# A change to a kernel

A Trainium2 kernel in Tile for eight cores. Each change is traced through the code before it is run; then its result is given, and at the end why.

## The inputs

From the reference program:

~~~python
kernel_name = 'mk_prb_d1_jaxref_r4_54702a'
~~~

The reference program's inputs, by name, type and shape, before any split over the cores:

~~~text
L0_attn_x: bfloat16 [2, 1024, 512]
L0_attn_wq: bfloat16 [512, 512]
L0_attn_bq: bfloat16 [512]
L0_attn_wk: bfloat16 [512, 512]
L0_attn_bk: bfloat16 [512]
L0_attn_wv: bfloat16 [512, 512]
L0_attn_bv: bfloat16 [512]
L0_attn_wo: bfloat16 [512, 512]
L0_attn_bo: bfloat16 [512]
L0_ffn_W_router: bfloat16 [512, 8]
L0_ffn_W_gate: bfloat16 [512, 1376]
L0_ffn_W_up: bfloat16 [512, 1376]
L0_ffn_W_down: bfloat16 [1376, 512]
L0_ffn_sA_gate: bfloat16 [512, 8]
L0_ffn_sB_gate: bfloat16 [8, 1376]
L0_ffn_sA_up: bfloat16 [512, 8]
L0_ffn_sB_up: bfloat16 [8, 1376]
L0_ffn_sA_down: bfloat16 [1376, 8]
L0_ffn_sB_down: bfloat16 [8, 512]
L0_ffn_A_gate: bfloat16 [8, 512, 8]
L0_ffn_B_gate: bfloat16 [8, 8, 1376]
L0_ffn_A_up: bfloat16 [8, 512, 8]
L0_ffn_B_up: bfloat16 [8, 8, 1376]
L0_ffn_A_down: bfloat16 [8, 1376, 8]
L0_ffn_B_down: bfloat16 [8, 8, 512]
L0_ffn_expert_bias: bfloat16 [8]
~~~

## The kernel

This version passes the check below.

~~~python
import concourse.bass as bass
import concourse.tile as tile
from concourse import mybir
from concourse.masks import make_identity
from concourse.libnrt import (
    PhysicalAddress,
    get_dma_mask_from_physical,
    logical_to_physical_core_id,
)
BF = mybir.dt.bfloat16
F32 = mybir.dt.float32
ALU = mybir.AluOpType
ACTF = mybir.ActivationFunctionType
AX = mybir.AxisListType
D = 512
H = 16
DFF = 1376
FM = 1280
FT = DFF - FM
BLK = [(0, 256, 2), (256, 512, 4), (768, 608, 4)]
TILES = [(b, slice(j, 128 * n, n), 128) for b, (_, _, n) in enumerate(BLK) for j in range(n)] + [(2, slice(512, 608), FT)]
NT = len(TILES)
OFF = [0, 2, 6]
PAIRS = [(0, 1), (2, 3), (4, 5), (6, 7), (8, 9), (10,)]
T = 2
E8 = 8
def input_shard_spec():
    sq = (("core_a", "core_b"), "hbm")
    return {
        "L0_attn_x": ("core_a", ("core_b", "hbm"), None),
        "L0_attn_wq": sq,
        "L0_attn_wk": sq,
        "L0_attn_wv": sq,
        "L0_attn_wo": sq,
    }
def kernel(tc, ins, outs):
    nc = tc.nc
    a = lambda n: ins["L0_attn_" + n]
    f = lambda n: ins["L0_ffn_" + n]
    out = outs[0]
    groups = [list(range(8))]
    with (
        tc.tile_pool(name="w", bufs=1) as wp,
        tc.tile_pool(name="s", bufs=1) as sp,
        tc.tile_pool(name="tmp", bufs=2) as tp,
        tc.tile_pool(name="ps", bufs=1, space=bass.MemoryType.PSUM) as pp,
    ):
        def bank(shape, dtype, tag, bufs):
            return pp.tile(shape, dtype, tag=tag, name=tag, bufs=bufs)
        def cols(k):
            return slice(256 * (k // 2) + k % 2, 256 * (k // 2) + 256, 2)
        with tc.manual_schedule():
            body(nc, tc, wp, sp, tp, bank, cols, a, f, out, groups)
def body(nc, tc, wp, sp, tp, bank, cols, a, f, out, groups):
    ones = sp.tile([128, 256], BF, name="ones")
    nc.vector.memset(ones[:], 1.0)
    ident = sp.tile([128, 128], BF, name="ident")
    make_identity(nc, ident[:])
    eps = sp.tile([128, 1], F32, name="eps")
    nc.vector.memset(eps[:], 1e-5)
    expo = sp.tile([128, 1], F32, name="expo")
    sd = sp.tile([128, T], F32, name="sd")
    mask = sp.tile([128, 128], BF, name="mask")
    nc.vector.memset(mask[:], 0.0)
    for q in range(4):
        nc.vector.memset(mask[32 * q : 32 * q + 32, 32 * q : 32 * q + 32], 1.0)
    wsel = sp.tile([128, T, 9], F32, name="wsel")
    nc.vector.memset(wsel[:, :, 0:1], 0.125)
    lans = sp.tile([128, T, 4, 32], BF, name="lans")
    nc.vector.memset(lans[:], 0.0)
    pid = nc.vector.partition_id()
    va_sb = sp.tile([128, T, 4, 130], BF, name="va_sb")
    nc.vector.memset(va_sb[:, :, :, 128:130], 1.0)
    x_sb = sp.tile([128, T, D], BF, name="x_sb")
    x_v = a("x")[:, :, :].rearrange("b (p t) d -> p (b t) d", t=T)
    nc.sync.dma_start(out=x_sb[:, 0, :], in_=x_v[:, 0, :])
    nc.scalar.dma_start(out=x_sb[:, 1, :], in_=x_v[:, 1, :])
    nc.scalar.activation(expo[:], eps[:], ACTF.Sqrt)
    ws_sb = wp.tile([128, 4, 256], BF, name="ws_sb")
    def load_ws(i):
        nc.sync.dma_start(out=ws_sb[:, i, :], in_=a(("wk", "wv", "wq", "wo")[i])[:, :])
    def load_row(name):
        t = wp.tile([1, D], BF, name=name + "_row")
        nc.gpsimd.dma_start(out=t[:], in_=a(name)[:].rearrange("(o c) -> o c", o=1))
        return t
    A_raw = wp.tile([128, 18, 4, 8], BF, name="A_raw")
    def load_a(i, nm):
        for h in range(2):
            nc.sync.dma_start(
                out=A_raw[:, 8 * i : 8 * i + 8, 2 * h : 2 * h + 2, :].rearrange("p e k r -> p e (k r)"),
                in_=f("A_" + nm)[:, 256 * h : 256 * h + 256, :].rearrange("e (p k) r -> p e (k r)", k=2),
            )
        nc.sync.dma_start(
            out=A_raw[:, 16 + i, :, :].rearrange("p (h k) r -> p h (k r)", h=2),
            in_=f("sA_" + nm)[:, :].rearrange("(h p k) r -> p h (k r)", h=2, k=2),
        )
    W_sb = {}
    for nm in ("gate", "up"):
        W_sb[nm] = [wp.tile([128, 4, c], BF, name=f"W_{nm}{b}") for b, (_, c, _) in enumerate(BLK)]
    def load_w(b, nm, eng):
        base, c, _ = BLK[b]
        for h in range(2):
            eng.dma_start(
                out=W_sb[nm][b][:, 2 * h : 2 * h + 2, :],
                in_=f("W_" + nm)[256 * h : 256 * h + 256, base : base + c].rearrange("(p k) f -> p k f", k=2),
            )
    Bx = wp.tile([128, DFF], BF, name="Bx")
    Bs = wp.tile([128, DFF], BF, name="Bs")
    load_ws(0)
    load_ws(1)
    load_w(0, "up", nc.gpsimd)
    load_w(0, "gate", nc.sync)
    load_ws(2)
    eb_sb = wp.tile([128, E8], BF, name="eb_sb")
    wall = [wp.tile([128, 8, 256], BF, name=f"wall{i}") for i in range(4)]
    first = tc.collective(replica_groups=groups, shared_outs=[w[:] for w in wall[0:3]], sems=3)
    cc = first.__enter__()
    wr_sb = wp.tile([128, 4, E8], BF, name="wr_sb")
    nc.gpsimd.dma_start(
        out=wr_sb[:].rearrange("p (h k) e -> p h (k e)", h=2),
        in_=f("W_router")[:, :].rearrange("(h p k) e -> p h (k e)", h=2, k=2),
    )
    bk_row = load_row("bk")
    cc.wait_entry_barrier(synchronizes=[w[:] for w in wall[0:3]])
    load_ws(3)
    nc.sync.dma_start(out=eb_sb[:], in_=f("expert_bias")[:].rearrange("(o c) -> o c", o=1).to_broadcast([128, E8]))
    warm = bank([128, 256], F32, "g", 2)
    for i in range(10):
        nc.tensor.matmul(warm[:], lhsT=ones[:, 0:128], rhs=ones[:], start=True, stop=True)
    st = sp.tile([128, T, 6], F32, name="st")
    mv = sp.tile([128, T, 2], F32, name="mv")
    rstd = sp.tile([128, T], F32, name="rstd")
    nrstd = sp.tile([128, T], F32, name="nrstd")
    nmean = sp.tile([128, T], F32, name="nmean")
    xn = sp.tile([128, T, D], BF, name="xn")
    xT = sp.tile([128, 4, T, 128], BF, name="xT")
    xnT = sp.tile([128, 4, T, 128], BF, name="xnT")
    def transpose_x(src, t, tag):
        ps = bank([128, 4, 128], BF, tag, 2)
        for k in range(4):
            nc.tensor.transpose(ps[:, k, :], src[:, t, cols(k)], ident[:])
        return ps
    wsT = [wp.tile([128, 2, 128], BF, name=f"wsT{i}") for i in range(4)]
    def transpose_ws(i):
        ps = bank([128, 2, 128], BF, "tr", 2)
        for kk in range(2):
            nc.tensor.transpose(ps[:, kk, :], ws_sb[:, i, kk::2], ident[:])
        return ps
    def share(cc, i, sem):
        return cc.remote_dma_broadcast_einops(
            wall[i][:], wsT[i][:].rearrange("p k c -> p (k c)"), remote_sem=sem, repeat="R p c -> S p R c"
        )
    wv4 = [w[:].rearrange("p (j h) (k c) -> p j h k c", h=2, k=2) for w in wall]
    def sq_rhs(i, k):
        return wv4[i][:, :, k // 2, k % 2, :]
    def sq_lhsT(i, k, j):
        return wv4[i][:, j, k // 2, k % 2, :]
    for t in range(T):
        nc.vector.bn_stats(st[:, t, :], x_sb[:, t, :])
        nc.vector.bn_aggr(mv[:, t, :], st[:, t, :])
    def xn_of(t):
        nc.vector.reciprocal(rstd[:, t : t + 1], sd[:, t : t + 1])
        nc.vector.tensor_scalar(
            xn[:, t, :], x_sb[:, t, :], mv[:, t, 0:1], rstd[:, t : t + 1], ALU.subtract, ALU.mult
        )
    nc.scalar.activation(sd[:, 0:1], mv[:, 0, 1:2], ACTF.Sqrt, bias=eps[:])
    def gu_bank(nm):
        return bank([128, 2, 256], F32, "g" if nm == "gate" else "u", 2)
    def gu_mm(nm, i, ps, s_, first):
        for jx, j in enumerate(PAIRS[i]):
            b, cs_, rows = TILES[j]
            for k in range(4):
                nc.tensor.matmul(
                    ps[0:rows, jx, s_],
                    lhsT=W_sb[nm][b][:, k, cs_],
                    rhs=xnT[:, k, :, :].rearrange("p t c -> p (t c)")[:, s_],
                    start=(first and jx == 0 and k == 0),
                    stop=False,
                )
    def gu_main(nm, i):
        ps = gu_bank(nm)
        gu_mm(nm, i, ps, slice(0, 256), True)
        return ps
    H0, H1 = slice(0, 128), slice(128, 256)
    xps = [transpose_x(x_sb, 0, "misc")]
    wps = transpose_ws(0)
    nc.scalar.copy(wsT[0][:], wps[:])
    nc.scalar.activation(sd[:, 1:2], mv[:, 1, 1:2], ACTF.Sqrt, bias=eps[:])
    xn_of(0)
    xn_of(1)
    xps.append(transpose_x(x_sb, 1, "misc"))
    wps = transpose_ws(1)
    nc.scalar.copy(wsT[1][:], wps[:])
    ps = transpose_x(xn, 0, "u")
    nc.scalar.copy(xnT[:, :, 0, :], ps[:])
    wps = transpose_ws(2)
    nc.scalar.copy(wsT[2][:], wps[:])
    G, U = {}, {}
    U[0] = gu_bank("up")
    gu_mm("up", 0, U[0], H0, True)
    ps = transpose_x(xn, 1, "tr")
    nc.vector.tensor_copy(xnT[:, :, 1, :], ps[:])
    nc.scalar.copy(xT[:, :, 0, :], xps[0][:])
    nc.vector.tensor_copy(xT[:, :, 1, :], xps[1][:])
    nc.scalar.activation(expo[:], eps[:], ACTF.Exp)
    G[0] = gu_bank("gate")
    gu_mm("gate", 0, G[0], H0, True)
    gu_mm("up", 0, U[0], H1, False)
    rl = bank([128, 3, E8], F32, "misc", 2)
    for k in range(4):
        nc.tensor.matmul(rl[:, 2, :], lhsT=ones[:, 0:128], rhs=wr_sb[:, k, :], start=(k == 0), stop=(k == 3))
    for t in range(T):
        for k in range(4):
            nc.tensor.matmul(rl[:, t, :], lhsT=xT[:, k, t, :], rhs=wr_sb[:, k, :], start=(k == 0), stop=(k == 3))
    gu_mm("gate", 0, G[0], H1, False)
    incs = [share(cc, i, cc.sems[i]) for i in range(2)]
    bq_sb = wp.tile([128, 4], BF, name="bq_sb")
    with nc.allow_non_contiguous_dma(reason="bias column"):
        nc.gpsimd.dma_start(out=bq_sb[:], in_=a("bq")[:].rearrange("(j p) -> p j", p=128))
    incs.append(share(cc, 2, cc.sems[2]))
    nc.gpsimd.memset(A_raw[0:1, 0, 0, 0:1], 0.0)
    load_a(0, "gate")
    load_a(1, "up")
    for i in range(3):
        cc.wait_inc(cc.sems[i], incs[i], acquire=[wall[i][:]])
    first.__exit__(None, None, None)
    load_w(1, "gate", nc.sync)
    load_w(1, "up", nc.sync)
    for i, nm in enumerate(("gate", "up")):
        nc.sync.dma_start(out=Bx[64 * i : 64 * i + 64, :], in_=f("B_" + nm)[:, :, :].rearrange("e r f -> (e r) f"))
        for q in range(2):
            r0 = 64 * i + 32 * q
            nc.sync.dma_start(out=Bs[r0 : r0 + 8, :], in_=f("sB_" + nm)[:, :])
    load_w(2, "gate", nc.sync)
    load_w(2, "up", nc.sync)
    bv_c = wp.tile([128, 4, 32], BF, name="bv_c")
    for q in range(4):
        src = a("bv")[:].rearrange("(o j q e) -> o q j e", o=1, q=4, e=32)[:, q, :, :]
        nc.sync.dma_start(out=bv_c[32 * q : 32 * q + 32, :, :], in_=src.to_broadcast([32, 4, 32]))
    nc.vector.tensor_scalar(nmean[:], mv[:, :, 0], -1.0, None, ALU.mult)
    nc.vector.tensor_scalar(nrstd[:], rstd[:], -1.0, None, ALU.mult)
    cs = sp.tile([128, E8], F32, name="cs")
    nc.vector.tensor_copy(cs[:], rl[:, 2, :])
    lg = sp.tile([128, T, E8], F32, name="lg")
    ex = sp.tile([128, T, E8], F32, name="ex")
    for t in range(T):
        nc.vector.scalar_tensor_tensor(lg[:, t, :], cs[:], nmean[:, t : t + 1], rl[:, t, :], ALU.mult, ALU.add)
    for t in range(T):
        nc.vector.tensor_scalar(lg[:, t, :], lg[:, t, :], nrstd[:, t : t + 1], 80.0, ALU.mult, ALU.min)
    nc.scalar.activation(ex[:], lg[:], ACTF.Exp)
    sc = sp.tile([128, T, E8], F32, name="sc")
    nc.vector.tensor_scalar(ex[:], ex[:], 1.0, None, ALU.add)
    nc.vector.reciprocal(sc[:], ex[:])
    bi = sp.tile([128, T, E8], F32, name="bi")
    nc.vector.tensor_tensor(bi[:], sc[:], eb_sb[:].unsqueeze(1).to_broadcast([128, T, E8]), ALU.add)
    m8 = sp.tile([128, T, 8], F32, name="m8")
    rp = sp.tile([128, T, 8], F32, name="rp")
    for t in range(T):
        nc.vector.max(m8[:, t, :], bi[:, t, :])
    nc.vector.memset(m8[:, :, 2:8], -3.0e38)
    for t in range(T):
        nc.vector.match_replace(rp[:, t, :], m8[:, t, :], bi[:, t, :], 3.0e38)
    sel = sp.tile([128, T, E8], F32, name="sel")
    nc.vector.tensor_tensor(sel[:], rp[:], bi[:], ALU.not_equal)
    nc.vector.tensor_tensor(sel[:], sel[:], sc[:], ALU.mult)
    sm = sp.tile([128, T], F32, name="sm")
    nc.vector.tensor_reduce(sm[:], sel[:], AX.X, ALU.add)
    nc.vector.tensor_scalar(sm[:], sm[:], 1e-8, 8.0, ALU.add, ALU.mult)
    rs = sp.tile([128, T], F32, name="rs")
    nc.vector.reciprocal(rs[:], sm[:])
    nc.vector.tensor_tensor(
        wsel[:, :, 1:9], sel[:], rs[:].unsqueeze(2).to_broadcast([128, T, E8]), ALU.mult
    )
    wps = transpose_ws(3)
    nc.scalar.copy(wsT[3][:], wps[:])
    kk_sb = sp.tile([128, T, D], BF, name="kk_sb")
    kps = []
    for t in range(T):
        kp = bank([128, D], F32, "g" if t == 0 else "tr", 2)
        nc.tensor.matmul(kp[:], lhsT=ones[0:1, 0:128], rhs=bk_row[:], start=True, stop=False)
        kps.append(kp)
    for t in range(T):
        kp = kps[t]
        for k in range(4):
            nc.tensor.matmul(kp[:], lhsT=xnT[:, k, t, :], rhs=sq_rhs(0, k), start=False, stop=(k == 3))
        r = tp.tile([128, D], F32, name="kr")
        e = tp.tile([128, D], F32, name="ke")
        nc.scalar.activation(r[:], kp[:], ACTF.Relu, scale=-1.0)
        nc.scalar.activation(e[:], r[:], ACTF.Exp, scale=-1.0)
        nc.vector.scalar_tensor_tensor(kk_sb[:, t, :], kp[:], 1.0, e[:], ALU.add, ALU.max)
    for t in range(T):
        vp = bank([128, 4, 128], F32, "u" if t == 0 else "misc", 2)
        for k in range(4):
            nc.tensor.matmul(vp[:], lhsT=xnT[:, k, t, :], rhs=sq_rhs(1, k), start=(k == 0), stop=(k == 3))
        nc.scalar.copy(va_sb[:, t, :, 0:128], vp[:])
    bqn = sp.tile([128, 4], F32, name="bqn")
    bqp = sp.tile([128, 4], F32, name="bqp")
    nc.vector.tensor_scalar(bqn[:], bq_sb[:], -1.0, None, ALU.mult)
    nc.vector.tensor_scalar(bqp[:], bq_sb[:], 1.0, None, ALU.add)
    qT = sp.tile([128, 4, T * 128], BF, name="qT")
    def q_mm(jj):
        qp = bank([128, 2, 256], F32, "tr", 2)
        for j in range(2):
            jb = jj * 2 + j
            for k in range(4):
                nc.tensor.matmul(
                    qp[:, j, :], lhsT=sq_lhsT(2, k, jb), rhs=xnT[:, k, :, :], start=(k == 0), stop=(k == 3)
                )
        return qp
    def q_elu(jj, qp):
        r = tp.tile([128, 2, 256], F32, name="kr")
        e = tp.tile([128, 2, 256], F32, name="ke")
        for j in range(2):
            nc.scalar.activation(r[:, j, :], qp[:, j, :], ACTF.Relu, scale=-1.0, bias=bqn[:, 2 * jj + j : 2 * jj + j + 1])
        nc.scalar.activation(e[:], r[:], ACTF.Exp, scale=-1.0)
        for j in range(2):
            jb = jj * 2 + j
            nc.vector.scalar_tensor_tensor(
                qT[:, jb, :], qp[:, j, :], bqp[:, jb : jb + 1], e[:, j, :], ALU.add, ALU.max
            )
    kv_my = sp.tile([128, 4, 33], BF, name="kv_my")
    kv_all = sp.tile([128, 8, 4 * 33], BF, name="kv_all")
    DB = BLK + [(FM, FT, 1)]
    wd_sb = [wp.tile([min(128, c), n, D], BF, name=f"wd{b}") for b, (_, c, n) in enumerate(DB)]
    q0 = q_mm(0)
    lap = bank([128, T, 144], F32, "misc", 2)
    for t in range(T):
        for k in range(4):
            nc.tensor.matmul(
                lap[:, t, :], lhsT=xnT[:, k, t, :], rhs=A_raw[:, :, k, :], start=(t == 0 and k == 0), stop=(t == 1 and k == 3)
            )
    lan = sp.tile([128, T, 128], BF, name="lan")
    for t in range(T):
        nc.vector.tensor_tensor(
            lan[:, t, :].rearrange("p (g e r) -> p g e r", g=2, e=8),
            lap[:, t, 0:128].rearrange("p (g e r) -> p g e r", g=2, e=8),
            wsel[:, t, 1:9].unsqueeze(1).unsqueeze(3).to_broadcast([128, 2, 8, 8]),
            ALU.mult,
        )
        nc.scalar.activation(
            lans[:, t, :, 0:8].rearrange("p (g a) r -> p g a r", g=2),
            lap[:, t, 128:144].rearrange("p (g r) -> p g r", g=2).unsqueeze(2).to_broadcast([128, 2, 2, 8]),
            ACTF.Copy,
            scale=0.125,
        )
    for jj in range(2):
        kvp = bank([128, 2, 130], F32, "misc", 2)
        for j in range(2):
            jb = jj * 2 + j
            for t in range(T):
                nc.tensor.matmul(
                    kvp[:, j, :],
                    lhsT=kk_sb[:, t, jb * 128 : jb * 128 + 128],
                    rhs=va_sb[:, t, jb, :],
                    start=(t == 0),
                    stop=(t == T - 1),
                )
        copy = nc.vector.tensor_copy if jj == 0 else nc.scalar.copy
        for q in range(4):
            s = slice(32 * q, 32 * q + 32)
            copy(kv_my[s, 2 * jj : 2 * jj + 2, 0:32], kvp[s, :, 32 * q : 32 * q + 32])
        copy(kv_my[:, 2 * jj : 2 * jj + 2, 32:33], kvp[:, :, 128:129])
    q_elu(0, q0)
    G[1] = gu_main("gate", 1)
    lat = bank([128, 2, T, 128], BF, "tr", 2)
    for t in range(T):
        nc.tensor.transpose(lat[:, 0, t, :], lan[:, t, :], ident[:])
        nc.tensor.transpose(lat[:, 1, t, :], lans[:, t, :, :].rearrange("p g r -> p (g r)"), ident[:])
    la = sp.tile([128, 2, 256], BF, name="la")
    nc.vector.tensor_copy(la[:].rearrange("p i c -> p (i c)"), lat[:].rearrange("p i t c -> p (i t c)"))
    U[1] = gu_main("up", 1)
    hT = [sp.tile([128, 2, 256], BF, name=f"hT{i}") for i in range(len(PAIRS))]
    def bcols(t, j):
        b, cs_, _ = TILES[j]
        return t[:, slice(BLK[b][0] + cs_.start, BLK[b][0] + cs_.stop, cs_.step)]
    def lora(ia, ib):
        for i in (ia, ib):
            for jx, j in enumerate(PAIRS[i]):
                rows = TILES[j][2]
                for ps, r0 in ((G[i], 0), (U[i], 64)):
                    nc.tensor.matmul(
                        ps[0:rows, jx, :],
                        lhsT=bcols(Bx, j)[r0 : r0 + 64, :],
                        rhs=la[r0 : r0 + 64, 0, :],
                        start=False,
                        stop=False,
                    )
        for jx in range(2):
            for q, i in enumerate((ia, ib)):
                if jx < len(PAIRS[i]):
                    j = PAIRS[i][jx]
                    rows = TILES[j][2]
                    for ps, r0 in ((G[i], 32 * q), (U[i], 64 + 32 * q)):
                        nc.tensor.matmul(
                            ps[0:rows, jx, :],
                            lhsT=bcols(Bs, j)[r0 : r0 + 8, :],
                            rhs=la[r0 : r0 + 8, 1, :],
                            start=False,
                            stop=(jx == len(PAIRS[i]) - 1),
                        )
    def act(ia, ib):
        S = {}
        for i in (ia, ib):
            n, rows = len(PAIRS[i]), TILES[PAIRS[i][0]][2]
            th = tp.tile([128, 2, 256], F32, name="th")
            S[i] = (n, rows, th)
            nc.scalar.activation(th[0:rows, 0:n, :], G[i][0:rows, 0:n, :], ACTF.Tanh, scale=0.5)
            nc.vector.scalar_tensor_tensor(
                th[0:rows, 0:n, :], th[0:rows, 0:n, :], 1.0, G[i][0:rows, 0:n, :], ALU.add, ALU.mult
            )
        for i in (ia, ib):
            n, rows, th = S[i]
            nc.vector.scalar_tensor_tensor(
                hT[i][0:rows, 0:n, :], th[0:rows, 0:n, :], 0.5, U[i][0:rows, 0:n, :], ALU.mult, ALU.mult
            )
    lora(0, 1)
    q1 = q_mm(1)
    act(0, 1)
    q_elu(1, q1)
    with tc.collective(replica_groups=groups, shared_outs=[wall[3][:], kv_all[:]], sems=2) as cc:
        inckv = cc.remote_dma_broadcast_einops(
            kv_all[:], kv_my[:].rearrange("p j e -> p (j e)"), remote_sem=cc.sems[0], repeat="R p c -> S p R c"
        )
        cc.wait_inc(cc.sems[0], inckv, acquire=[kv_all[:]])
        inco = share(cc, 3, cc.sems[1])
        for b in (1, 2, 3):
            nc.gpsimd.memset(wd_sb[b][0:1, 0, 0:1], 0.0)
        cc.wait_inc(cc.sems[1], inco, acquire=[wall[3][:]])
    for b, (base, c, n) in enumerate(DB):
        p = min(128, c)
        rows = slice(base, base + p * n)
        nc.sync.dma_start(out=wd_sb[b][:], in_=f("W_down")[rows, :].rearrange("(p j) d -> p j d", j=n))
    Ad_sb = []
    Bd_sb = wp.tile([72, D], BF, name="Bd_sb")
    with nc.allow_non_contiguous_dma(reason="narrow factors"):
        for b, (base, c, n) in enumerate(DB):
            p = min(128, c)
            rows = slice(base, base + p * n)
            t = wp.tile([p, 9, n, 8], BF, name=f"Ad{b}")
            nc.sync.dma_start(out=t[:, 0, :, :], in_=f("sA_down")[rows, :].rearrange("(p j) r -> p j r", j=n))
            nc.sync.dma_start(out=t[:, 1:9, :, :], in_=f("A_down")[:, rows, :].rearrange("e (p j) r -> p e j r", j=n))
            Ad_sb.append(t)
    nc.sync.dma_start(out=Bd_sb[0:8, :], in_=f("sB_down")[:, :])
    nc.sync.dma_start(out=Bd_sb[8:72, :], in_=f("B_down")[:, :, :].rearrange("e r d -> (e r) d"))
    bo_b = wp.tile([128, D], BF, name="bo_b")
    nc.sync.dma_start(out=bo_b[:], in_=a("bo")[:].rearrange("(o c) -> o c", o=1).to_broadcast([128, D]))
    kvs = sp.tile([128, 4, 33], F32, name="kvs")
    base = (pid // 4) * 4
    nc.vector.tensor_reduce(
        kvs[:], kv_all[:, bass.ds(base, 4), :].rearrange("p r (j e) -> p j e r", j=4), AX.X, ALU.add
    )
    kvk = sp.tile([128, 4, 132], BF, name="kvk")
    kvf = sp.tile([128, 4, 32], F32, name="kvf")
    nc.vector.tensor_tensor(kvf[:], bv_c[:], kvs[:, :, 32:33].to_broadcast([128, 4, 32]), ALU.mult)
    nc.vector.tensor_tensor(kvf[:], kvf[:], kvs[:, :, 0:32], ALU.add)
    nc.vector.tensor_tensor(
        kvk[:, :, 0:128].rearrange("p j (q e) -> p j q e", q=4),
        kvf[:].unsqueeze(2).to_broadcast([128, 4, 4, 32]),
        mask[:].rearrange("p (q e) -> p q e", q=4).unsqueeze(1).to_broadcast([128, 4, 4, 32]),
        ALU.mult,
    )
    nc.vector.tensor_tensor(
        kvk[:, :, 128:132],
        mask[:, 0:128:32].unsqueeze(1).to_broadcast([128, 4, 4]),
        kvs[:, :, 32:33].to_broadcast([128, 4, 4]),
        ALU.mult,
    )
    xb = sp.tile([128, T, D], F32, name="xb")
    for t in range(T):
        nc.gpsimd.tensor_tensor(xb[:, t, :], x_sb[:, t, :], bo_b[:], ALU.add)
    G[2] = gu_main("gate", 2)
    G[3] = gu_main("gate", 3)
    U[2] = gu_main("up", 2)
    U[3] = gu_main("up", 3)
    lora(2, 3)
    act(2, 3)
    oT = sp.tile([128, 4, 256], BF, name="oT")
    o_sbs = [sp.tile([128, 4, 4, 32], BF, name=f"o_sb{t}") for t in range(T)]
    def nd_mm(t, jj, tag):
        nd = bank([128, 2, 132], F32, tag, 2)
        for j in range(2):
            nc.tensor.matmul(
                nd[:, j, :], lhsT=qT[:, 2 * jj + j, 128 * t : 128 * t + 128], rhs=kvk[:, 2 * jj + j, :], start=True, stop=True
            )
        rd = tp.tile([128, 2, 4], F32, name="rd")
        nc.vector.tensor_scalar(rd[:], nd[:, :, 128:132], 1e-8, None, ALU.add)
        nc.vector.reciprocal(rd[:], rd[:])
        nc.vector.tensor_tensor(
            o_sbs[t][:, 2 * jj : 2 * jj + 2, :, :],
            nd[:, :, 0:128].rearrange("p j (q e) -> p j q e", q=4),
            rd[:].unsqueeze(3).to_broadcast([128, 2, 4, 32]),
            ALU.mult,
        )
    nd_mm(0, 0, "misc")
    nd_mm(0, 1, "misc")
    nd_mm(1, 0, "tr")
    CH = [(0, 0, 512), (1, 0, 256), (1, 256, 256)]
    GR = [(1, 4), (4, 8)]
    mine = [sp.tile([128, n], BF, name=f"mine{c}") for c, (_, _, n) in enumerate(CH)]
    every = [sp.tile([128, 8, n], BF, name=f"every{c}") for c, (_, _, n) in enumerate(CH)]
    h2n = sp.tile([128, T, 72], BF, name="h2n")
    h2 = sp.tile([72, 256], BF, name="h2")
    def h_of(j, t):
        return hT[j // 2][0 : TILES[j][2], j % 2, 128 * t : 128 * t + 128]
    def out_attn(c, op):
        t, c0, n = CH[c]
        for k in range(4):
            r = sq_rhs(3, k)[:, c0 // 128 : (c0 + n) // 128, :]
            nc.tensor.matmul(op[:], lhsT=oT[:, k, 128 * t : 128 * t + 128], rhs=r, start=False, stop=False)
    def out_ffn(c, op, j0, j1):
        t, c0, n = CH[c]
        for j in range(j0, j1):
            b, _, rows = TILES[j]
            w = wd_sb[3][:, 0, c0 : c0 + n] if rows == FT else wd_sb[b][:, j - OFF[b], c0 : c0 + n]
            nc.tensor.matmul(op[:], lhsT=h_of(j, t), rhs=w, start=(j == 0), stop=False)
    def lora_down(t):
        h2p = bank([128, 72], F32, "misc", 2)
        for j, (b, _, rows) in enumerate(TILES):
            w = Ad_sb[3][:, :, 0, :] if rows == FT else Ad_sb[b][:, :, j - OFF[b], :]
            nc.tensor.matmul(h2p[:], lhsT=h_of(j, t), rhs=w, start=(j == 0), stop=(j == NT - 1))
        nc.vector.tensor_tensor(
            h2n[:, t, :].rearrange("p (e r) -> p e r", e=9),
            h2p[:].rearrange("p (e r) -> p e r", e=9),
            wsel[:, t, :].unsqueeze(2).to_broadcast([128, 9, 8]),
            ALU.mult,
        )
    def turn_h2(t):
        ps = bank([72, 128], BF, "misc", 2)
        nc.tensor.transpose(ps[:], h2n[:, t, :], ident[:])
        nc.scalar.copy(h2[:, 128 * t : 128 * t + 128], ps[:])
    def finish(c, op):
        t, c0, n = CH[c]
        nc.tensor.matmul(op[:], lhsT=h2[:, 128 * t : 128 * t + 128], rhs=Bd_sb[:, c0 : c0 + n], start=False, stop=True)
        nc.vector.tensor_tensor(mine[c][:], op[:], xb[:, t, c0 : c0 + n], ALU.add)
    def out_bank(c):
        return bank([128, CH[c][2]], F32, "tr", 2)
    def turn_o(t):
        ps = bank([128, 4, 128], BF, "misc", 2)
        o_f = o_sbs[t][:].rearrange("p j q e -> p (j q e)")
        for k in range(4):
            nc.tensor.transpose(ps[:, k, :], o_f[:, cols(k)], ident[:])
        nc.scalar.copy(oT[:, :, 128 * t : 128 * t + 128], ps[:])
    op = out_bank(0)
    out_ffn(0, op, 0, 2)
    nd_mm(1, 1, "misc")
    G[4] = gu_main("gate", 4)
    G[5] = gu_main("gate", 5)
    U[4] = gu_main("up", 4)
    U[5] = gu_main("up", 5)
    lora(4, 5)
    act(4, 5)
    turn_o(0)
    turn_o(1)
    out_ffn(0, op, 2, 8)
    out_attn(0, op)
    lora_down(0)
    lora_down(1)
    out_ffn(0, op, 8, NT)
    turn_h2(0)
    turn_h2(1)
    op1 = out_bank(1)
    out_ffn(1, op1, 0, 4)
    finish(0, op)
    out_ffn(1, op1, 4, NT)
    out_attn(1, op1)
    finish(1, op1)
    op2 = out_bank(2)
    out_ffn(2, op2, 0, NT)
    out_attn(2, op2)
    finish(2, op2)
    out_v = out[:, :, :].flatten_outer_dims().rearrange("(r p t) d -> t p r d", r=8, t=T)
    with tc.collective(replica_groups=groups, shared_outs=[e[:] for e in every], sems=len(CH) * len(GR)) as cc:
        for arm in tc.SwitchCoreId([mybir.EngineType.Pool, mybir.EngineType.SP], n=128):
            rank = arm.logical % 8
            root = arm.logical - rank
            if rank == 0:
                cc.wait_entry_barrier(synchronizes=[e[:] for e in every])
                for c, (t, c0, n) in enumerate(CH):
                    nc.sync.dma_start(out=out_v[t][:, 0, c0 : c0 + n], in_=mine[c][:])
                    for g, (r0, r1) in enumerate(GR):
                        inc = 0
                        for r in range(r0, r1):
                            src = logical_to_physical_core_id(root + r, arm.node_id_4)
                            inc += get_dma_mask_from_physical(src, int(arm) % 128).bit_count()
                        cc.wait_inc(cc.sems[2 * c + g], inc, acquire=[every[c][:, r0:r1, :]])
                        nc.sync.dma_start(out=out_v[t][:, r0:r1, c0 : c0 + n], in_=every[c][:, r0:r1, :])
            else:
                dst = logical_to_physical_core_id(root, arm.node_id_4)
                pa = PhysicalAddress.from_phys(dst)
                m = get_dma_mask_from_physical(int(arm) % 128, dst)
                for c in range(len(CH)):
                    cc.remote_dma(
                        every[c][:, rank, :],
                        mine[c][:],
                        remote_sem=cc.sems[2 * c + (rank >= GR[1][0])],
                        pid=pa.pnc,
                        routing_id=pa.rid,
                        dma_engine_mask=m,
                    )
~~~

## The check

Each version is built for the chip and then run in the instruction-level simulator with its race detector on. The run must end, and the outputs must be finite and agree with the reference within bounds. A version can fail by a data race, a semaphore race, a deadlock, NaN or inf, wrong values, a read of memory that it has not written, or a refusal by the build. The simulator fills memory that was never written with NaN and refuses most reads of bytes that still belong to an earlier tile. Tile gives a tile its slot at its first write; tiles of one tag take their slots in the order in which the code first writes them, while other ready work may be reordered; a deadlock over slots is found when the kernel is built.

## Change 1, to the kernel above

~~~diff
--- before.py
+++ after.py
@@ -74,11 +74,11 @@
     x_sb = sp.tile([128, T, D], BF, name="x_sb")
     x_v = a("x")[:, :, :].rearrange("b (p t) d -> p (b t) d", t=T)
     nc.sync.dma_start(out=x_sb[:, 0, :], in_=x_v[:, 0, :])
-    nc.scalar.dma_start(out=x_sb[:, 1, :], in_=x_v[:, 1, :])
+    ws_sb = wp.tile([128, 4, 256], BF, name="ws_sb")
+    def load_ws(i, eng=nc.sync):
+        eng.dma_start(out=ws_sb[:, i, :], in_=a(("wk", "wv", "wq", "wo")[i])[:, :])
+    load_ws(0, nc.scalar)
     nc.scalar.activation(expo[:], eps[:], ACTF.Sqrt)
-    ws_sb = wp.tile([128, 4, 256], BF, name="ws_sb")
-    def load_ws(i):
-        nc.sync.dma_start(out=ws_sb[:, i, :], in_=a(("wk", "wv", "wq", "wo")[i])[:, :])
     def load_row(name):
         t = wp.tile([1, D], BF, name=name + "_row")
         nc.gpsimd.dma_start(out=t[:], in_=a(name)[:].rearrange("(o c) -> o c", o=1))
@@ -106,7 +106,7 @@
             )
     Bx = wp.tile([128, DFF], BF, name="Bx")
     Bs = wp.tile([128, DFF], BF, name="Bs")
-    load_ws(0)
+    nc.sync.dma_start(out=x_sb[:, 1, :], in_=x_v[:, 1, :])
     load_ws(1)
     load_w(0, "up", nc.gpsimd)
     load_w(0, "gate", nc.sync)
@@ -155,17 +155,19 @@
         return wv4[i][:, :, k // 2, k % 2, :]
     def sq_lhsT(i, k, j):
         return wv4[i][:, j, k // 2, k % 2, :]
-    for t in range(T):
-        nc.vector.bn_stats(st[:, t, :], x_sb[:, t, :])
-        nc.vector.bn_aggr(mv[:, t, :], st[:, t, :])
     def xn_of(t):
         nc.vector.reciprocal(rstd[:, t : t + 1], sd[:, t : t + 1])
         nc.vector.tensor_scalar(
             xn[:, t, :], x_sb[:, t, :], mv[:, t, 0:1], rstd[:, t : t + 1], ALU.subtract, ALU.mult
         )
-    nc.scalar.activation(sd[:, 0:1], mv[:, 0, 1:2], ACTF.Sqrt, bias=eps[:])
-    def gu_bank(nm):
-        return bank([128, 2, 256], F32, "g" if nm == "gate" else "u", 2)
+    nc.vector.bn_stats(st[:, 0, :], x_sb[:, 0, :])
+    nc.vector.bn_aggr(mv[:, 0, :], st[:, 0, :])
+    nc.vector.bn_stats(st[:, 1, :], x_sb[:, 1, :])
+    xn_of(0)
+    nc.vector.bn_aggr(mv[:, 1, :], st[:, 1, :])
+    xn_of(1)
+    def gu_bank(nm, tag=None):
+        return bank([128, 2, 256], F32, tag or ("g" if nm == "gate" else "u"), 2)
     def gu_mm(nm, i, ps, s_, first):
         for jx, j in enumerate(PAIRS[i]):
             b, cs_, rows = TILES[j]
@@ -177,29 +179,28 @@
                     start=(first and jx == 0 and k == 0),
                     stop=False,
                 )
-    def gu_main(nm, i):
-        ps = gu_bank(nm)
+    def gu_main(nm, i, tag=None):
+        ps = gu_bank(nm, tag)
         gu_mm(nm, i, ps, slice(0, 256), True)
         return ps
     H0, H1 = slice(0, 128), slice(128, 256)
-    xps = [transpose_x(x_sb, 0, "misc")]
     wps = transpose_ws(0)
     nc.scalar.copy(wsT[0][:], wps[:])
-    nc.scalar.activation(sd[:, 1:2], mv[:, 1, 1:2], ACTF.Sqrt, bias=eps[:])
-    xn_of(0)
-    xn_of(1)
-    xps.append(transpose_x(x_sb, 1, "misc"))
+    nc.scalar.activation(sd[:, 0:1], mv[:, 0, 1:2], ACTF.Sqrt, bias=eps[:])
+    xps = [transpose_x(x_sb, 0, "misc")]
     wps = transpose_ws(1)
     nc.scalar.copy(wsT[1][:], wps[:])
+    xps.append(transpose_x(x_sb, 1, "misc"))
+    nc.scalar.activation(sd[:, 1:2], mv[:, 1, 1:2], ACTF.Sqrt, bias=eps[:])
     ps = transpose_x(xn, 0, "u")
     nc.scalar.copy(xnT[:, :, 0, :], ps[:])
     wps = transpose_ws(2)
     nc.scalar.copy(wsT[2][:], wps[:])
+    ps = transpose_x(xn, 1, "tr")
+    nc.vector.tensor_copy(xnT[:, :, 1, :], ps[:])
     G, U = {}, {}
     U[0] = gu_bank("up")
     gu_mm("up", 0, U[0], H0, True)
-    ps = transpose_x(xn, 1, "tr")
-    nc.vector.tensor_copy(xnT[:, :, 1, :], ps[:])
     nc.scalar.copy(xT[:, :, 0, :], xps[0][:])
     nc.vector.tensor_copy(xT[:, :, 1, :], xps[1][:])
     nc.scalar.activation(expo[:], eps[:], ACTF.Exp)
@@ -323,26 +324,6 @@
     DB = BLK + [(FM, FT, 1)]
     wd_sb = [wp.tile([min(128, c), n, D], BF, name=f"wd{b}") for b, (_, c, n) in enumerate(DB)]
     q0 = q_mm(0)
-    lap = bank([128, T, 144], F32, "misc", 2)
-    for t in range(T):
-        for k in range(4):
-            nc.tensor.matmul(
-                lap[:, t, :], lhsT=xnT[:, k, t, :], rhs=A_raw[:, :, k, :], start=(t == 0 and k == 0), stop=(t == 1 and k == 3)
-            )
-    lan = sp.tile([128, T, 128], BF, name="lan")
-    for t in range(T):
-        nc.vector.tensor_tensor(
-            lan[:, t, :].rearrange("p (g e r) -> p g e r", g=2, e=8),
-            lap[:, t, 0:128].rearrange("p (g e r) -> p g e r", g=2, e=8),
-            wsel[:, t, 1:9].unsqueeze(1).unsqueeze(3).to_broadcast([128, 2, 8, 8]),
-            ALU.mult,
-        )
-        nc.scalar.activation(
-            lans[:, t, :, 0:8].rearrange("p (g a) r -> p g a r", g=2),
-            lap[:, t, 128:144].rearrange("p (g r) -> p g r", g=2).unsqueeze(2).to_broadcast([128, 2, 2, 8]),
-            ACTF.Copy,
-            scale=0.125,
-        )
     for jj in range(2):
         kvp = bank([128, 2, 130], F32, "misc", 2)
         for j in range(2):
@@ -360,14 +341,37 @@
             s = slice(32 * q, 32 * q + 32)
             copy(kv_my[s, 2 * jj : 2 * jj + 2, 0:32], kvp[s, :, 32 * q : 32 * q + 32])
         copy(kv_my[:, 2 * jj : 2 * jj + 2, 32:33], kvp[:, :, 128:129])
-    q_elu(0, q0)
+    lap = bank([128, T, 144], F32, "tr", 2)
+    for t in range(T):
+        for k in range(4):
+            nc.tensor.matmul(
+                lap[:, t, :], lhsT=xnT[:, k, t, :], rhs=A_raw[:, :, k, :], start=(t == 0 and k == 0), stop=(t == 1 and k == 3)
+            )
+    lan = sp.tile([128, T, 128], BF, name="lan")
+    for t in range(T):
+        nc.vector.tensor_tensor(
+            lan[:, t, :].rearrange("p (g e r) -> p g e r", g=2, e=8),
+            lap[:, t, 0:128].rearrange("p (g e r) -> p g e r", g=2, e=8),
+            wsel[:, t, 1:9].unsqueeze(1).unsqueeze(3).to_broadcast([128, 2, 8, 8]),
+            ALU.mult,
+        )
+        nc.vector.tensor_scalar(
+            lans[:, t, :, 0:8].rearrange("p (g a) r -> p g a r", g=2),
+            lap[:, t, 128:144].rearrange("p (g r) -> p g r", g=2).unsqueeze(2).to_broadcast([128, 2, 2, 8]),
+            0.125,
+            None,
+            ALU.mult,
+        )
+    q1 = q_mm(1)
     G[1] = gu_main("gate", 1)
-    lat = bank([128, 2, T, 128], BF, "tr", 2)
+    lat = bank([128, 2, T, 128], BF, "misc", 2)
     for t in range(T):
         nc.tensor.transpose(lat[:, 0, t, :], lan[:, t, :], ident[:])
         nc.tensor.transpose(lat[:, 1, t, :], lans[:, t, :, :].rearrange("p g r -> p (g r)"), ident[:])
     la = sp.tile([128, 2, 256], BF, name="la")
     nc.vector.tensor_copy(la[:].rearrange("p i c -> p (i c)"), lat[:].rearrange("p i t c -> p (i t c)"))
+    q_elu(0, q0)
+    q_elu(1, q1)
     U[1] = gu_main("up", 1)
     hT = [sp.tile([128, 2, 256], BF, name=f"hT{i}") for i in range(len(PAIRS))]
     def bcols(t, j):
@@ -399,24 +403,13 @@
                             stop=(jx == len(PAIRS[i]) - 1),
                         )
     def act(ia, ib):
-        S = {}
         for i in (ia, ib):
             n, rows = len(PAIRS[i]), TILES[PAIRS[i][0]][2]
-            th = tp.tile([128, 2, 256], F32, name="th")
-            S[i] = (n, rows, th)
-            nc.scalar.activation(th[0:rows, 0:n, :], G[i][0:rows, 0:n, :], ACTF.Tanh, scale=0.5)
-            nc.vector.scalar_tensor_tensor(
-                th[0:rows, 0:n, :], th[0:rows, 0:n, :], 1.0, G[i][0:rows, 0:n, :], ALU.add, ALU.mult
-            )
-        for i in (ia, ib):
-            n, rows, th = S[i]
-            nc.vector.scalar_tensor_tensor(
-                hT[i][0:rows, 0:n, :], th[0:rows, 0:n, :], 0.5, U[i][0:rows, 0:n, :], ALU.mult, ALU.mult
-            )
+            sg = tp.tile([128, 2, 256], F32, name="sg")
+            nc.scalar.activation(sg[0:rows, 0:n, :], G[i][0:rows, 0:n, :], ACTF.Silu)
+            nc.vector.tensor_tensor(hT[i][0:rows, 0:n, :], sg[0:rows, 0:n, :], U[i][0:rows, 0:n, :], ALU.mult)
     lora(0, 1)
-    q1 = q_mm(1)
     act(0, 1)
-    q_elu(1, q1)
     with tc.collective(replica_groups=groups, shared_outs=[wall[3][:], kv_all[:]], sems=2) as cc:
         inckv = cc.remote_dma_broadcast_einops(
             kv_all[:], kv_my[:].rearrange("p j e -> p (j e)"), remote_sem=cc.sems[0], repeat="R p c -> S p R c"
@@ -468,32 +461,31 @@
     xb = sp.tile([128, T, D], F32, name="xb")
     for t in range(T):
         nc.gpsimd.tensor_tensor(xb[:, t, :], x_sb[:, t, :], bo_b[:], ALU.add)
-    G[2] = gu_main("gate", 2)
+    G[2] = gu_main("gate", 2, "misc")
+    U[2] = gu_main("up", 2, "misc")
     G[3] = gu_main("gate", 3)
-    U[2] = gu_main("up", 2)
     U[3] = gu_main("up", 3)
+    oT = sp.tile([128, 4, 256], BF, name="oT")
+    o_sb = sp.tile([128, T, 4, 4, 32], BF, name="o_sb")
+    den = bank([128, T, 4, 4], F32, "g", 2)
+    num = [bank([128, 4, 128], F32, "tr", 2) for t in range(T)]
+    for t in range(T):
+        for j in range(4):
+            q_ = qT[:, j, 128 * t : 128 * t + 128]
+            nc.tensor.matmul(den[:, t, j, :], lhsT=q_, rhs=kvk[:, j, 128:132], start=True, stop=True)
+            nc.tensor.matmul(num[t][:, j, :], lhsT=q_, rhs=kvk[:, j, 0:128], start=True, stop=True)
+    rd = sp.tile([128, T, 4, 4], F32, name="rd")
+    nc.vector.tensor_scalar(rd[:], den[:], 1e-8, None, ALU.add)
+    nc.vector.reciprocal(rd[:], rd[:])
+    for t in range(T):
+        nc.vector.tensor_tensor(
+            o_sb[:, t, :, :, :],
+            num[t][:].rearrange("p j (q e) -> p j q e", q=4),
+            rd[:, t, :, :].unsqueeze(3).to_broadcast([128, 4, 4, 32]),
+            ALU.mult,
+        )
     lora(2, 3)
     act(2, 3)
-    oT = sp.tile([128, 4, 256], BF, name="oT")
-    o_sbs = [sp.tile([128, 4, 4, 32], BF, name=f"o_sb{t}") for t in range(T)]
-    def nd_mm(t, jj, tag):
-        nd = bank([128, 2, 132], F32, tag, 2)
-        for j in range(2):
-            nc.tensor.matmul(
-                nd[:, j, :], lhsT=qT[:, 2 * jj + j, 128 * t : 128 * t + 128], rhs=kvk[:, 2 * jj + j, :], start=True, stop=True
-            )
-        rd = tp.tile([128, 2, 4], F32, name="rd")
-        nc.vector.tensor_scalar(rd[:], nd[:, :, 128:132], 1e-8, None, ALU.add)
-        nc.vector.reciprocal(rd[:], rd[:])
-        nc.vector.tensor_tensor(
-            o_sbs[t][:, 2 * jj : 2 * jj + 2, :, :],
-            nd[:, :, 0:128].rearrange("p j (q e) -> p j q e", q=4),
-            rd[:].unsqueeze(3).to_broadcast([128, 2, 4, 32]),
-            ALU.mult,
-        )
-    nd_mm(0, 0, "misc")
-    nd_mm(0, 1, "misc")
-    nd_mm(1, 0, "tr")
     CH = [(0, 0, 512), (1, 0, 256), (1, 256, 256)]
     GR = [(1, 4), (4, 8)]
     mine = [sp.tile([128, n], BF, name=f"mine{c}") for c, (_, _, n) in enumerate(CH)]
@@ -536,13 +528,12 @@
         return bank([128, CH[c][2]], F32, "tr", 2)
     def turn_o(t):
         ps = bank([128, 4, 128], BF, "misc", 2)
-        o_f = o_sbs[t][:].rearrange("p j q e -> p (j q e)")
+        o_f = o_sb[:, t, :, :, :].rearrange("p j q e -> p (j q e)")
         for k in range(4):
             nc.tensor.transpose(ps[:, k, :], o_f[:, cols(k)], ident[:])
         nc.scalar.copy(oT[:, :, 128 * t : 128 * t + 128], ps[:])
     op = out_bank(0)
     out_ffn(0, op, 0, 2)
-    nd_mm(1, 1, "misc")
     G[4] = gu_main("gate", 4)
     G[5] = gu_main("gate", 5)
     U[4] = gu_main("up", 4)
~~~

### Trace

1. Hunks in order.
   - Input loads: `x_sb[:, 1, :]` moves from the scalar queue to the sync queue; `load_ws` gains `eng`, and `load_ws(0, nc.scalar)` takes the old place. Buffers `x_sb`, `ws_sb`.
   - Statistics: the `for t` loop and the first Sqrt are removed. `bn_stats`, `bn_aggr`, `xn_of(0)` and `xn_of(1)` are written in a row. Buffers `st`, `mv`, `sd`, `rstd`, `xn`.
   - `gu_bank` and `gu_main` gain an optional `tag`.
   - Transposes: `transpose_ws(0)` goes first. The two Sqrt activations into `sd` come among the transposes. `transpose_x(xn, 1, "tr")` goes ahead of `U[0]`.
   - `lap` moves after the `kvp` loop and goes from "misc" to "tr". The `lans` scaling moves from ScalarE to VectorE.
   - `q1 = q_mm(1)` moves ahead of `G[1]`; `lat` goes from "tr" to "misc"; both `q_elu` calls follow `la`.
   - `act` becomes a Silu and one multiply, with new temporary `sg`.
   - `G[2]` and `U[2]` take "misc". `nd_mm` is replaced by `den` ("g") and two `num` tiles ("tr"), with `o_sb` and a single `rd`. `turn_o` reads `o_sb`.

2. Loads. `ws_sb` and `load_ws` are now defined before their first call. The default `eng=nc.sync` serves calls 1, 2 and 3, and index 0 is loaded once, on the scalar queue. `x_sb[:, 1, :]` is written by `nc.sync.dma_start(out=x_sb[:, 1, :], in_=x_v[:, 1, :])` ahead of `bn_stats(st[:, 1, :], ...)` in the text. Both writers precede their readers, so this hunk is sound.

3. Statistics: who writes `sd` before its first read? The new text order is:
   - `nc.vector.bn_stats(st[:, 0, :], x_sb[:, 0, :])`
   - `nc.vector.bn_aggr(mv[:, 0, :], st[:, 0, :])`
   - `nc.vector.bn_stats(st[:, 1, :], x_sb[:, 1, :])`
   - `xn_of(0)`, whose first line is `nc.vector.reciprocal(rstd[:, t : t + 1], sd[:, t : t + 1])` with t = 0
   - `bn_aggr` for t = 1, then `xn_of(1)`, which reads `sd[:, 1:2]`.
   
   The writer `nc.scalar.activation(sd[:, 0:1], mv[:, 0, 1:2], ACTF.Sqrt, bias=eps[:])` stands later, after `wps = transpose_ws(0)` and its copy. The writer of `sd[:, 1:2]` is later still, after the second `transpose_x(x_sb, ...)`.

4. Is there an earlier write under the same name? `sd = sp.tile([128, T], F32, name="sd")` is followed by no memset. `nc.scalar.activation(expo[:], eps[:], ACTF.Sqrt)` writes `expo`, not `sd`. The memsets written above the reciprocal cover `ones`, `eps`, `mask`, `lans` and parts of `wsel` and `va_sb`. So no write of `sd` stands above the reciprocal.

5. Could `xn_of` be a deferred definition that executes later? It is a plain Python function, and its calls emit the reciprocal and the `tensor_scalar` at the place of the call. Dependencies come from the access history in the order in which the code emits instructions. The later Sqrt is therefore a write after a read: it has to wait for the reciprocal, not the reverse. Reordering ready work cannot put the writer first, since that pair is then ordered read first. `manual_schedule` gives no printed line that turns a later write into a producer.

6. Consequence: the t = 0 reciprocal reads a [128, 1] column of fp32 that nobody has written. Tile hands `sd` a slot only at its first write, so at this read the tile has none; if an address were given anyway, the bytes would be unwritten NaN. The same holds for t = 1. It does not depend on the schedule. The following `tensor_scalar` would carry the bad `rstd` into `xn`, then `xnT` and everything after it.

7. PSUM slots around `q1`. Can "tr" lock up? `q0` and `lap` hold the two "tr" slots. `q1` is written on PE before the `lat` transposes, while `q0` is released only by `q_elu(0, q0)`, written on DVE after the `la` copy, which needs `lat`. If `q1` had to take the slot of `q0`, PE and DVE would wait on each other.
   The tag "g" in the passing code settles the rule: `warm`, `G[0]`, `kp` for t = 0, `G[1]`. Strict rotation would give `G[1]` the slot of `G[0]`, still unread by `act(0, 1)`, which needs `lora(0, 1)`, and that comes after `G[1]` on PE; that would be a cycle in a version that passes. So a slot freed earlier is taken. `lap` is freed by the `lan` and `lans` operations on VectorE, which precede the `la` copy and need nothing from `q1`. `q1` takes the slot of `lap`, and no cycle forms.

8. Other tags. `lat` in "misc" needs a `kvp` tile released, and both are read before it by the `kv_my` copies. `G[2]` and `U[2]` take "misc" after `lat` and the last `kvp`. `G[3]`, then `den`, use "g" after `act(0, 1)` releases `G[0]` and `G[1]`; `G[4]` and `G[5]` follow the readers of `den` and `G[3]`. `num` holds both "tr" slots until the two VectorE multiplies; `op = out_bank(0)` waits for one of them, and neither needs `op`. `turn_o` takes "misc" after `act(2, 3)`. No cycle appears.

9. Sizes and legality. `num[t]` is 4 x 128 x 4 = 2048 bytes, one bank; `den` is 2 x 4 x 4 x 4 = 128 bytes. Each group there is a single matmul with `start=True, stop=True`, so clearing the has-written bits of the bank loses no partial sum, since the Trainium skill's PSUM page says that only bits and not data are cleared. The `tensor_tensor` for `o_sb` takes one tensor input from PSUM (`num`) and one from SBUF (`rd`). `hT` likewise takes `sg` from SBUF and `U[i]` from PSUM. The `lans` `tensor_scalar` reads one PSUM operand and writes SBUF.

10. Values elsewhere. The old `act` computes 0.5 * (1 + tanh(g/2)) * g * u, which is silu(g) * u, the new form. `o_sb[:, t]` has the same j, q, e order as the old `o_sbs[t]`. `den` uses columns 128:132 of `kvk` and `num` uses 0:128, the same split as before. These hunks add no fault.

11. Weighing. Steps 3 to 6 give a certain fault, met near the start on every core: `sd` is read by `xn_of(0)` before either Sqrt writes it. NaN downstream would be the consequence of that same read if it were let through, so it ranks behind. The slot question of step 7 closes on the reuse already needed by `G[1]`. The forecast is a failure on a read of memory never written.

Verdict before the run: it reads memory that it has not written, or goes out of bounds (chance of passing: 3 in 100).

### Result

The version read memory that it had not written, or went out of bounds.

~~~text
concourse.bass_interp.WorkerFailure: Worker process crashed during simulation: 1 (exit code 1), 2 (exit code 1), 3 (exit code 1), 4 (exit code 1), 5 (exit code 1), 6 (exit code 1), 7 (exit code 1), 8 (exit code 1)
Worker 1 raised RuntimeError: Attempt to read data for sbuf tensor sd_118 (id: 10) accessed memory that's uninitialized
(The other workers' errors are in this exception's `raised`, and on stderr.)
~~~

## Trying a fix

Steps 3 to 6 found this fault. The message's sbuf tensor `sd_118` is the tile `sd`; `xn_of(0)` reads `sd[:, 0:1]` ahead of its Sqrt, and `xn_of(1)` repeats the slip with `sd[:, 1:2]`. Both calls must follow their writers.

~~~diff
--- before.py
+++ after.py
@@ -164,7 +164,4 @@
     nc.vector.bn_aggr(mv[:, 0, :], st[:, 0, :])
     nc.vector.bn_stats(st[:, 1, :], x_sb[:, 1, :])
-    xn_of(0)
-    nc.vector.bn_aggr(mv[:, 1, :], st[:, 1, :])
-    xn_of(1)
     def gu_bank(nm, tag=None):
         return bank([128, 2, 256], F32, tag or ("g" if nm == "gate" else "u"), 2)
@@ -188,4 +185,6 @@
     nc.scalar.copy(wsT[0][:], wps[:])
     nc.scalar.activation(sd[:, 0:1], mv[:, 0, 1:2], ACTF.Sqrt, bias=eps[:])
+    xn_of(0)
+    nc.vector.bn_aggr(mv[:, 1, :], st[:, 1, :])
     xps = [transpose_x(x_sb, 0, "misc")]
     wps = transpose_ws(1)
@@ -193,4 +192,5 @@
     xps.append(transpose_x(x_sb, 1, "misc"))
     nc.scalar.activation(sd[:, 1:2], mv[:, 1, 1:2], ACTF.Sqrt, bias=eps[:])
+    xn_of(1)
     ps = transpose_x(xn, 0, "u")
     nc.scalar.copy(xnT[:, :, 0, :], ps[:])
~~~

Each reciprocal now follows its Sqrt, and each Sqrt follows the `bn_aggr` that fills its `mv` column. VectorE and ScalarE each keep the order that the change gave them, and `xn` is complete before its transposes. No tile or byte is added. The first fault stopped the run early, so the slot reuse for `q1`, the new `Silu` and the `den` and `num` tiles are still untested. They look sound, which leaves a modest risk. Chance of passing: 85 in 100.

The patched version passed the check.

The run confirms that the patched version ends, with finite outputs that agree with the reference; it was not run on a chip. The patch cures the fault and gives up no part of the change: the VectorE and ScalarE instructions keep the order that the change gave each engine. Moving the two Sqrt activations up to the `bn_aggr` lines would be another place to mend, at the price of that ScalarE order. The three hunks were tested only together. The try called the slot reuse for `q1` untested, which is too broad: a deadlock over slots is found when the kernel is built, and change 1 reached the simulator, so its build had already found no such deadlock. What remained untested was the running of those tiles.

## Why change 1 failed

The deciding rule is that dependencies follow the order in which the code emits instructions: a write emitted after a read can only follow that read, and cannot become its producer. It rests on the code's order and the access history that Tile keeps, and the run of the patched version agrees with it. Before the change both Sqrt lines stood ahead of `xn_of(0)` and `xn_of(1)`, and that alone protected the two reads.

A chip would be harmed too (not run): the code makes `rstd`, then `xn`, from leftover bytes instead of the square roots.

The trace in hindsight. Steps 3 to 5 decided it: the order of calls, the missing earlier write of `sd`, and the fact that a later Sqrt cannot become the producer. Step 6 offered two outcomes, a tile without a slot or unwritten bytes at a given address. The version was built and the simulator reported the read during simulation, so the second is what happened. Step 7 inferred slot reuse from the passing kernel's `warm`, `G[0]`, `kp`, `G[1]` rather than from a printed rule. The patched version keeps the `q1`, `lap`, `lat`, `num` and `den` lines and passed, so the check found no fault in what steps 7 to 10 concluded. No second fault was hidden behind the first.

To carry over. When a change moves calls of a helper that emits instructions, check for every tile the helper reads that its writer is emitted above the new call place, as with `sd` and `xn_of` here.
